# A change to a kernel

A Trainium2 kernel in raw Bass. Each change is traced through the code before it is run; then its result is given, and at the end why.

## The inputs

From the reference program:

~~~python
kernel_name = 'mk_gnn_resnorm_d4_gnn_r16_b71bc1'
~~~

The reference program's inputs, by name, type and shape:

~~~text
x: float32 [6250, 128]
src: int32 [106250]
dst: int32 [106250]
L0_gnn_lin_w: float32 [128, 128]
L0_gnn_lin_b: float32 [128]
L0_gnn_weight: float32 [3, 128, 128]
L0_gnn_w_ih: float32 [384, 128]
L0_gnn_w_hh: float32 [384, 128]
L0_gnn_b_ih: float32 [384]
L0_gnn_b_hh: float32 [384]
L1_gnn_hyperedge_weight: float32 [6250]
L1_gnn_W: float32 [128, 128]
L1_gnn_b: float32 [128]
L1_gnn_gamma: float32 [128]
L1_gnn_beta: float32 [128]
L2_gnn_kernel: float32 [128, 128]
L2_gnn_kernel1: float32 [128, 128]
L2_gnn_kernel2: float32 [128, 128]
L2_gnn_gamma: float32 [128]
L2_gnn_beta: float32 [128]
L3_gnn_We1: float32 [256, 128]
L3_gnn_be1: float32 [128]
L3_gnn_We2: float32 [128, 128]
L3_gnn_be2: float32 [128]
L3_gnn_Wn1: float32 [256, 128]
L3_gnn_bn1: float32 [128]
L3_gnn_Wn2: float32 [128, 128]
L3_gnn_bn2: float32 [128]
~~~

## The kernel

This version passes the check below. Parts that the changes do not touch are left out, as marked.

~~~python
import math
from contextlib import ExitStack
import concourse.bass as bass
from concourse import mybir
F32 = mybir.dt.float32
F32R = mybir.dt.float32r
F16 = mybir.dt.float16
BF16 = mybir.dt.bfloat16
I32 = mybir.dt.int32
I16 = mybir.dt.int16
U8 = mybir.dt.uint8
ALU = mybir.AluOpType
ACT = mybir.ActivationFunctionType
AX_X = mybir.AxisListType.X
P = 128
N = 6250
E = 106250
NB = (N + P - 1) // P
NBP = 52
NP = NBP * P
CB = 2
CN = CB * P
NODE_ITERS = NP // (2 * CN)
NC = 2 * NODE_ITERS
EC = 832
E_FULL = E // EC
CH = 8
NEAR_BLOCKS = 30
VB = NEAR_BLOCKS + 2 * NB
NEAR_FROM = NB - NEAR_BLOCKS
WINDOW = 4
T = -(-((E + VB * (P - 1)) // P) // (2 * CH)) * 2 * CH
# ... lines 33 to 37 left out
W = 132
SC = 16
EDGE_TILES = P * EC // P
PAD_NODE = NB * P
NODE_BITS = 13
TG = -(-T // P)
MASKB = 128
ST = 250
# ... lines 46 to 56 stand in the diff
SPOTS = 6
LOOPS = CHUNKS // SPOTS
EDGE_ROWS = P * EC // P
ROW_GROUPS = EDGE_ROWS // CH
ROW_PAIRS = ROW_GROUPS // 2
BESIDE = 18
assert CHUNKS == SPOTS * LOOPS and EDGE_ROWS == 2 * CH * ROW_PAIRS and GROUPS < LOOPS and BESIDE % 2 == 0
assert VB * P + P <= 1 << KEY_BITS and KEY_BITS + 13 < 31 and VB <= P
KT = 4
TURNS = NBP // KT
TW = KT * GW
ROW = NBP * GW
CELLS = GROUPS * P * ROW
assert CELLS % GW == 0 and CELLS & (1 << 17) - 1 == 0 and P * EC < 1 << 17
RING = 4
# ... lines 72 to 81 stand in the diff
RELAID = 2
KEPT = SL - RELAID
PIECES = []
for reach in (10, 11, 12):
    PIECES.append(-(-(E * GW * reach // N + (-256 if reach == 12 else 256)) // P) - KEPT * SLW - sum(PIECES))
PIECES.append(RELAID * SLW - sum(PIECES))
assert min(PIECES) > 8
SCATTER_ORDER = (0, 1, 3, 2)
UNITS = [SLW] * KEPT + [PIECES[k] for k in SCATTER_ORDER]
FIRST_ORDER = list(range(GROUPS - 2)) + [GROUPS - 1]
FIRST_LAST = GROUPS - 2
EXT_FROM = len(FIRST_ORDER) * TURNS
LAST_FROM = EXT_FROM + len(FIRST_ORDER)
FIRST_TURNS = LAST_FROM + TURNS
# ... lines 96 to 114 left out
def turns(eng, count, body, peeled=1):
    for i in range(peeled):
        body(i)
    with eng.Fori(peeled, count) as i:
        body(i)
def gnn(nc, d):
    ctx = ExitStack()
    with ctx:
# ... lines 123 to 132 left out
        lower_r, x_nm = sb_as("x_nm", "lower_r", [P, NBP, P])
        lower_late, x_fm = sb_as("x_fm", "lower_late", [P, NP])
        acc = sb("acc", [P, NBP * W])
        stage_r, stage = sb_as("stage", "stage_r", [P, NBP * W])
        tiles_r, big = sb_as("big", "tiles_r", [P, 2 * NP])
# ... lines 138 to 140 left out
        cell_at = sb("cell_at", [P, EC], I32)
        cell_val = sb("cell_val", [P, EC], F16)
        halves_of = big[:, NP + 14 * CN:NP + 14 * CN + NBP * 6].rearrange("p (b s) -> p b s", s=6)
        rows_r, rows = sb_as("rows", "rows_r", [P, 2 * CH, W])
# ... lines 145 to 152 left out
        ident_h = sb("ident_h", [P, P], BF16)
        ident_c = sb("ident_c", [P, P], F16)
        degree = sb("degree", [P, TURNS + 1, NBP])
# ... lines 156 to 162 left out
        small = sb("small", [P, 6, NBP])
# ... lines 164 to 166 left out
        mv = sb("mv", [P, NBP, 2])
# ... lines 168 to 180 left out
        ps = ctx.enter_context(nc.psum_tensor("ps", [P, 8, 512], F32))
        acc_nm = acc[:, :].rearrange("p (b w) -> p b w", w=W)
        stage_nm = stage[:, :].rearrange("p (b w) -> p b w", w=W)
        stage_rows = stage[:, 0:NP].rearrange("p (b f) -> p b f", f=P)
        upper_rows = stage_r[:, 0:NP].rearrange("p (b f) -> p b f", f=P)
# ... lines 186 to 196 left out
        edge_a = [acc[:, k * S8:(k + 1) * S8] for k in range(8)]
        edge_b = [big[:, k * S8:(k + 1) * S8] for k in range(6)]
        packed, dst_s, src_s, int_a = [edge_a[k][:, 0:EC].bitcast(I32) for k in range(4)]
        bins = edge_a[6][:, 0:EC]
# ... lines 201 to 207 stand in the diff
        tail = NP + 14 * CN
        EQ_W = SHIFTS * SLW
        eq = [big[:, tail + k * EQ_W // 2:tail + (k + 1) * EQ_W // 2].bitcast(BF16)[:, 0:SHIFTS * SLW]
              .rearrange("p (m c) -> p m c", c=SLW) for k in range(4)]
        assert SHIFTS * SLW <= EQ_W
# ... lines 213 to 216 left out
        assert h + 2 * MASKB + 32 <= 2 * NP and EQ_W % 2 == 0
# ... lines 218 to 220 left out
        def slab(n):
            return slice(n * SLW, (n + 1) * SLW)
        ahead = edge_a[3][:, 0:EC]
        place = edge_a[4][:, 0:EC]
        chunk = edge_a[5][:, 0:EC].bitcast(I32)
        col_v = edge_a[6][:, 0:EC].bitcast(I32)
        first = edge_a[7][:, 0:EC]
        extra_n, extra = edge_b[4][:, 0:EC], edge_b[5][:, 0:EC]
        tile_ge = big[:, NP + 6 * CN:NP + 6 * CN + TP]
        later_half = big[:, NP + 6 * CN + TP:NP + 6 * CN + TP + T // 2]
        far_half = big[:, NP + 6 * CN + TP + T // 2:NP + 6 * CN + TP + T]
        blk0_h = big[:, tail:tail + EC // 2].bitcast(F16)
        mask_h = [edge_b[2 + s][:, 0:EC // 2].bitcast(F16) for s in range(2)]
        assert 6 * CN + 2 * TP <= 14 * CN and EC <= TP
        slot_at, slot_val = gather_idx[:, 0:EC], local[:, 0:EC].bitcast(I32)
        hot_low, hot_block = onehot[:, 0:EXT_BLOCKS, :], onehot[:, EXT_BLOCKS:2 * EXT_BLOCKS, 0:NBP]
        pair_idx = sb("pair_idx", [P, TG], I32)
        pair_blk = sb("pair_blk", [P, TG])
        flag = sb("flag", [P, 1], I32)
        real_block = sb("real_block", [P, 1])
        early_need = sb("early_need", [1, ROW_PAIRS], I32)
# ... lines 242 to 250 stand in the diff
        limits, many = group_f[0:1, 0, 0:GROUPS - 1], group_f[0:1, 1, 0:GROUPS - 1]
        assert 4 * len(BACK) <= 2 * CH
        rows_flat = rows[:, :, :].rearrange("p t w -> p (t w)")
        onehot_flat = onehot[:, :, :].rearrange("p t e -> p (t e)")
        zeros_h = rows_flat.bitcast(F16)[:, 0:TW]
        zeros_b = rows_flat.bitcast(BF16)[:, 0:GW]
        tile32 = [big[:, s * TW:(s + 1) * TW] for s in range(3)] + [rows_flat[:, 0:TW]]
        tile_r = [tiles_r[:, s * TW:(s + 1) * TW] for s in range(3)] + [rows_r[:, 0:TW]]
        raw_on = [onehot_flat.bitcast(F16)[:, s * TW:(s + 1) * TW] for s in range(2)]
        raw_big = raw_on + [big[:, tail + s * TW // 2:tail + (s + 1) * TW // 2].bitcast(F16) for s in range(2)]
        att_rows = x_fm[:, TW:TW + KT * P]
        raw_att = raw_on + [x_fm[:, s * TW // 2:(s + 1) * TW // 2].bitcast(F16) for s in range(2)]
        assert 3 * TW <= NP and 2 * CH * W >= TW and tail + TW <= 2 * NP
        ext_cut = big[:, NP:NP + DX]
        flips = [ps[:, 2 * q:2 * q + 2, :].rearrange("p b f -> p (b f)").bitcast(F16)
                 .rearrange("p (j m c) -> p j m c", j=KT, m=KT) for q in range(2)]
        turned = [big[:, at:at + TW // 2].bitcast(F16).rearrange("p (j m c) -> p j m c", j=KT, m=KT)
                  for at in [tail - (3 - s) * TW // 2 for s in range(3)] + [tail + TW]]
        assert tail - 3 * TW // 2 >= NP + DX and tail + 3 * TW // 2 <= 2 * NP and len(turned) == RING
        weight_sums = degree[:, :, :].rearrange("p t k -> p (t k)")[:, 0:GROUPS * NBP]
        weights_at = NP + DX
        weights_of = [big[:, weights_at + k * GW:weights_at + (k + 1) * GW] for k in range(2)]
        weighed_to = [big[:, at:at + GW] for at in [weights_at + k * GW for k in range(2, 2 + RING)] + [tail + TW, tail + TW + GW]]
        assert weights_at + (2 + RING) * GW <= tail and tail + TW + 2 * GW <= 2 * NP
        pairs_at = weights_at + 2 * GW
        pair_rows, pair_f, pair_src = [big[:, at:at + TP].rearrange("p (g e) -> p g e", g=TG)
                                       for at in (pairs_at, pairs_at + TP, tail + TW)]
# ... lines 278 to 280 left out
        assert whole + 1 < TG and left == P // 2
        assert pairs_at + 2 * TP <= tail and tail + TW + TP <= 2 * NP
        beside_at = TW + KT * P
        x3_cols = degree[:, :, :].rearrange("p t k -> p (t k)")[:, 0:KT * P]
        p_rows = [cell_at.bitcast(F32)[:, 0:KT * P], big[:, 3 * TW:3 * TW + KT * P]]
        assert TW + KT * P + 4 * CH * P <= NP and KT * P <= EC and 3 * TW + KT * P <= NP
        edges = dram("edges", (P * EC, 1), I32)
        hyper_row = dram("hyper_row", (NP, 1))
        relay_at = dram("relay_at", (RELAID * SLE, 1), I32)
        relay_val = dram("relay_val", (RELAID * SLE, 1), F16)
        edges_half = dram("edges_half", (P * EC, 1), I32)
        edges_halves = dram("edges_halves", (P * EC, 1), I32)
        edge_rows = dram("edge_rows", (P, EDGE_ROWS * P))
        adj_t = dram("adj_t", (CELLS + P * EC, 1), F16)
        adj_s = dram("adj_s", (CELLS, 1), F16)
        ext_node = dram("ext_node", (DX + SL * P, 1), I32)
        table = dram("table", (NP, P))
        local_rows = dram("local_rows", (TP, P), BF16)
        degree_row = dram("degree_row", (NP, 1))
# ... lines 300 to 308 left out
        tile_landed = [sem(f"tile_landed{s}") for s in range(RING)]
        rows_opened = sem("rows_opened")
        made = {}
        def S(name):
            if name not in made:
                made[name] = sem(name)
            return made[name]
# ... lines 316 to 321 left out
        turned_stored = [S(f"turned_stored{s}") for s in range(RING)]
        after_first = [Count(S(f"turned_stored{s}"), 16 * -(-(FIRST_TURNS - s) // RING)) for s in range(3)]
# ... lines 324 to 328 left out
        def F(name, tag):
            return Count(S(name), NC * (CUT if name == "cut" else TURNED).index(tag))
# ... lines 331 to 339 left out
        def rest(out, value, cut):
            return nc.vector.tensor_tensor(out, value, cut, ALU.subtract)
# ... lines 342 to 349 left out
        ring_ohT = stage[:, 0:2 * CH * P].rearrange("p (t e) -> p t e", e=P)
        ring_e = stage[:, 2 * CH * P:4 * CH * P].rearrange("p (t e) -> p t e", e=P)
        targets_at = NP + (SLOTS + 2) * CH * P
        targets = [big[:, targets_at + k * CH * P // 2:targets_at + (k + 1) * CH * P // 2].bitcast(BF16) for k in range(2)]
        assert 6 * CH * P <= NBP * W and (SLOTS + 3) * CH * P + T // WINDOW <= NP
        pair_ring = [x_fm[:, beside_at + k * 2 * CH * P:beside_at + (k + 1) * 2 * CH * P] for k in range(2)] +             [big[:, NP + SLOTS * CH * P:NP + (SLOTS + 2) * CH * P], stage[:, 4 * CH * P:6 * CH * P]]
        row_ring = [big[:, NP + k * CH * P:NP + (k + 1) * CH * P] for k in range(SLOTS)]
        slot_table = rows_flat[32:33, CH * P:CH * P + T].bitcast(I32)
        need_table, span_table = [big[32:33, 2 * NP - (2 - k) * CHUNKS:2 * NP - (1 - k) * CHUNKS].bitcast(I32) for k in range(2)]
        HOTS = 3
        block_table = rows_flat[0:1, CH * P:CH * P + T].bitcast(I32)
        window_table = big[0:1, 2 * NP - T // WINDOW:2 * NP].bitcast(I32)
        hot_ring = [onehot[:, k * CH:(k + 1) * CH, :] for k in range(2)] + \
            [rows_flat[:, 0:CH * P].rearrange("p (t e) -> p t e", e=P)]
# ... lines 364 to 366 left out
        hid_added = Count(S("added"), 2 * CHUNKS)
        assert CH * P + T <= 2 * CH * W and 2 * CHUNKS <= T // WINDOW and GW <= EC and SPOTS % HOTS == 0 and SPOTS % 2 == 0
        assert SPOTS % SLOTS == 0 and 2 * SPOTS % 3 == 0
        r_rows = big[:, NP:2 * NP]
        q_nm = big[:, 0:NP]
# ... lines 372 to 377 left out
        def kept(eng, which):
            return [eng.snap(r, min_val=0, max_val=NB - 1) for r in block_regs[eng, which]]
# ... lines 380 to 412 left out
        inverse_rows = step_down[0:NBP, :]
# ... lines 414 to 417 left out
        def matrix_sp(p, sp):
# ... lines 419 to 428 left out
            def body(n, g, first_turn, i):
                for t in range(TURNS):
                    turn, s = first_turn + t + STEP * i, (first_turn + t) % RING
                    if MODES[p] == "fm":
                        wait(sp, S("cast_act"), turn - RING + 1)
                    wait(sp, S("cast_dve"), turn - RING + 1)
# ... lines 435 to 439 left out
                    sp.dma_start(raw_tile(p, s), tiles[bass.ds(g * P, P), t * TW:(t + 1) * TW]
# ... lines 441 to 451 left out
        def landed(eng, first_turn, t, i, step=STEP):
            turn = first_turn + t
            eng.wait_ge(tile_landed[turn % RING], 16 * (turn // RING + 1) + 16 * (step // RING) * i)
        ALL, HEAD, REST = (0, KT), (0, 1), (1, KT)
        def first_sp(sp):
            tiles = adj_t[0:CELLS, :].rearrange("(r c) a -> r (c a)", c=ROW)
            def load(turn, g, t, blocks):
                wait(sp, S("cast_act"), turn - RING + 1)
                wait(sp, S("turned"), turn - RING + 1)
                span = slice(blocks[0] * GW, blocks[1] * GW)
                sp.dma_start(raw_tile(0, turn % RING)[:, span], tiles[g * P:(g + 1) * P, t * TW:(t + 1) * TW][:, span]
                             ).then_inc(tile_landed[turn % RING], 16)
# ... lines 464 to 466 left out
            for n, g in enumerate(FIRST_ORDER):
# ... lines 468 to 471 left out
            for n, g in enumerate(FIRST_ORDER):
                load(EXT_FROM + n, g, TURNS - 1, REST)
            group_there(FIRST_LAST)
            for t in range(TURNS):
                load(LAST_FROM + t, FIRST_LAST, t, ALL)
            for s in range(RING):
                sp.wait_ge(turned_stored[s], 16 * -(-(FIRST_TURNS - s) // RING))
        def first_act(act):
            def cast(turn, more, blocks):
                wait(act, S("tile_used"), turn - RING + 1 + more)
                s, span = turn % RING, slice(blocks[0] * GW, blocks[1] * GW)
                nc.scalar.copy(tile_r[s][:, span], raw_tile(0, s)[:, span]).then_inc(S("cast_act"), 1)
            tiles_s = adj_s.rearrange("(r c) a -> r (c a)", c=ROW)
            def store(turn, more, g, t, blocks):
                act.wait_ge(S("cast_dve"), turn + 1 + more)
                out = tiles_s[t * P:(t + 1) * P, bass.ds(g * TW, TW)].rearrange("r (j m c) -> r j (m c)", j=KT, m=KT)
                span = slice(blocks[0] * P, blocks[1] * P)
                nc.scalar.dma_start(out[:, :, span], turned[turn % RING].rearrange("p j m c -> p j (m c)")[:, :, span]
                                    ).then_inc(turned_stored[turn % RING], 16)
# ... lines 491 to 498 left out
            def rows_behind(n, g, before, turn, i):
                landed(act, turn, 0, i, LOOPED)
                cast(turn, LOOPED * i, REST)
                if n == 0 and isinstance(i, int):
                    for back_by in (2, 1):
                        store(turn - back_by, 0, FIRST_ORDER[-1], TURNS - back_by, ALL if back_by == 2 else HEAD)
# ... lines 505 to 508 left out
            for t in range(TURNS):
                landed(act, LAST_FROM, t, 0)
                cast(LAST_FROM + t, 0, ALL)
                if t == 0:
                    store(LAST_FROM - 1, 0, FIRST_ORDER[-1], TURNS - 1, REST)
                if t >= 2:
                    store(LAST_FROM + t - 2, 0, FIRST_LAST, t - 2, ALL)
            for t in (TURNS - 2, TURNS - 1):
                store(LAST_FROM + t, 0, FIRST_LAST, t, ALL)
        def first_pe(pe):
            def products(out, s, k, m, start, stop):
                tile = tile_r[s][:, m * GW:m * GW + out.shape[1]]
                nc.tensor.matmul(out, upper_rows[:, k, :], tile, start=start, stop=False, skip_group_check=True)
                return nc.tensor.matmul(out, lower_rows[:, k, :], tile, start=False, stop=stop, skip_group_check=True)
            def turn_over(turn, more, blocks):
                wait(pe, S("cast_dve"), turn - 1 + more)
                raw = raw_tile(0, turn % RING)
# ... lines 526 to 530 left out
            def tiles_of(n, first_turn, i, blocks):
                for t in range(TURNS):
                    turn, s = first_turn + t + STEP * i, (first_turn + t) % RING
                    landed(pe, first_turn, t, i)
                    turn_over(first_turn + t, STEP * i, ALL if t < TURNS - 1 else HEAD if blocks == NB else ALL)
                    pe.wait_ge(S("cast_act"), turn + 1)
                    for m in range(KT):
                        k = KT * t + m
                        if k < blocks:
                            last = products(psum_fm(0, n), s, k, m, k == 0, k == blocks - 1)
                    last.then_inc(S("tile_used"), 1)
            def body(n, g, before, first_turn, i):
                wait(pe, S("group_out"), n - 1 + LOOPED * i)
                tiles_of(n, first_turn, i, NB)
            def rows_behind(n, g, before, turn, i):
                landed(pe, turn, 0, i, LOOPED)
                turn_over(turn, LOOPED * i, REST)
                wait(pe, S("group_out"), len(FIRST_ORDER) + n - 1 + LOOPED * i)
                pe.wait_ge(S("cast_act"), turn + 1 + LOOPED * i)
# ... lines 550 to 557 stand in the diff
            for b in range(EXT_BLOCKS):
                last = nc.tensor.transpose(ps[:, 5, b * P:(b + 1) * P], ext_cut[:, b * P:(b + 1) * P], ident[:, :])
# ... lines 560 to 566 stand in the diff
                wait(dve, turned_stored[turn % RING], 16 * (turn // RING) + stored_more)
                hold(dve)
                of = slice(*blocks)
                for j in range(KT):
                    last = nc.vector.tensor_scalar(turned[turn % RING][:, j, of, :].rearrange("p m c -> p (m c)"),
# ... lines 572 to 578 left out
            def body(n, g, before, first_turn, i):
                for t in range(TURNS):
                    turned_out(first_turn + t, STEP * i, 16 * (STEP // RING) * i, g, t, ALL if t < TURNS - 1 else HEAD)
                    if t == 2 and not (n == 0 and isinstance(i, int)):
                        group_out(n - 1, before, first_turn + STEP * i)
            def rows_added(n, g, turn, i):
# ... lines 585 to 587 left out
                w = P if n == len(FIRST_ORDER) - 1 else GW
                block = acc[:, bass.ds(g * GW, w)]
                nc.vector.tensor_tensor(block, psum_fm(0, len(FIRST_ORDER) + n)[:, 0:w], block, ALU.add
                                        ).then_inc(S("group_out"), 1)
            def rows_behind(n, g, before, turn, i):
                turned_out(turn, LOOPED * i, 16 * (LOOPED // RING) * i, g, TURNS, REST)
# ... lines 594 to 597 left out
            nc.vector.tensor_copy(ext_cut, psum_fm(0, len(FIRST_ORDER) - 1)[:, P:P + DX]).then_inc(S("ext_cut"), 1)
            group_out(len(FIRST_ORDER) - 1, FIRST_ORDER[-1], EXT_FROM)
            split_ext(dve, 0)
            first_pass_ext(dve, rows_behind)
            rows_added(len(FIRST_ORDER) - 1, FIRST_ORDER[-1], LAST_FROM - 1, 0)
            g = FIRST_LAST
            for t in range(TURNS):
                turned_out(LAST_FROM + t, 0, 0, g, t, ALL)
            group_out(2 * len(FIRST_ORDER), g, FIRST_TURNS)
            dve.wait_ge(S("cast_dve"), FIRST_TURNS)
            chain(dve)(nc.vector.tensor_reduce(small[:, 4, :], degree[:, 0:TURNS, :].rearrange("p t k -> p k t"), AX_X, ALU.add))
        def matrix_act(p, act):
            def weighed(n, g, first_turn, i):
                for t in range(TURNS):
                    turn, s = first_turn + t + STEP * i, (first_turn + t) % RING
                    wait(act, S("tile_used"), turn - RING + 1)
                    act.sem_inc(S("act_held"), 1)
                    for m in range(KT):
                        if n == 0 and KT * t + m == NB:
# ... lines 617 to 649 left out
            def body(n, g, first_turn, i):
                for t in range(TURNS):
                    turn, s = first_turn + t + STEP * i, (first_turn + t) % RING
                    landed(act, first_turn, t, i)
                    wait(act, S("tile_used"), turn - RING + 1)
                    nc.scalar.copy(tile_r[s][:, 0:TW // 2], raw_tile(p, s)[:, 0:TW // 2]).then_inc(S("cast_act"), 1)
                    if p == SCALED and n == 0 and t == 8:
                        act.wait_ge(S("inverse_turned"), 1)
                        nc.scalar.copy(inverse_rows, ps[0:NBP, 0, 0:P]).then_inc(S("inverse_turned"), 1)
# ... lines 659 to 673 left out
        def matrix_pe(p, pe):
            mode = MODES[p]
            def body(n, g, first_turn, i):
                wait(pe, S("group_out"), groups_before(p) + n - 1 + LOOPED * i)
                for t in range(TURNS):
                    turn, s = first_turn + t + STEP * i, (first_turn + t) % RING
                    if p == SCALED and n == 0 and t == 7:
                        pe.wait_ge(S("inverse_done"), 2)
                        nc.tensor.transpose(ps[0:NBP, 0, 0:P], small[:, 5, :], ident[:, :]).then_inc(S("inverse_turned"), 1)
                    if p == SCALED and n == 0 and t == 10:
                        pe.wait_ge(S("pair_values"), 1)
                        for b in range(TG):
                            nc.tensor.transpose(ps[:, 1 + b // 4, (b % 4) * P:(b % 4 + 1) * P], pair_f[:, b, :], ident[:, :])
                        for b in range(whole):
                            nc.tensor.transpose(ps[:, 3 + b // 4, (b % 4) * P:(b % 4 + 1) * P], pair_src[:, b, :], ident[:, :])
# ... lines 689 to 695 stand in the diff
                                pe.wait_ge(S("weighed_first"), 1)
                            elif m == 0 or n == 0 and k == NB:
                                pe.wait_ge(S("cast_dve"), turn + 1)
                        elif m == 0:
# ... lines 700 to 702 left out
                        if n == 0 and k == NB:
# ... lines 704 to 706 left out
                                for b in range(EXT_BLOCKS):
                                    last = nc.tensor.transpose(ps[:, 5, b * P:(b + 1) * P], ext_cut[:, b * P:(b + 1) * P],
                                                               ident[:, :])
                                last.then_inc(S("ext_flipped"), 1)
# ... lines 711 to 726 stand in the diff
                    if mode == "att" and n > 0 and t == 6:
                        p_products(n - 1 + LOOPED * i)
            def x3_flips(q):
                pe.wait_ge(S("att_steps"), ATT_STEPS * q + ATT_STEPS)
# ... lines 731 to 733 left out
            def p_products(q):
                pe.wait_ge(S("x3_kept"), 2 * q + 2)
                wait(pe, S("p_kept"), q - 1)
                for b in range(KT):
                    last = nc.tensor.matmul(p_sums[:, b * P:(b + 1) * P], x3_cols[:, b * P:(b + 1) * P], w_e1[:, 0:P],
                                            start=True, stop=True, skip_group_check=True)
# ... lines 740 to 744 left out
        def split_ext(dve, p):
# ... lines 746 to 748 left out
            rest(lower_of(p)[:, NB:NBP, :].rearrange("p b f -> p (b f)"), ps[:, 5, 0:DX], ext_cut)
            nc.vector.tensor_copy(upper_rows[:, NB:NBP, :].rearrange("p b f -> p (b f)"), ext_cut
                                  ).then_inc(S("ext_kept"), 1)
        def matrix_dve(p, dve):
            mode = MODES[p]
            def group_out(n, g, used, i=0):
# ... lines 755 to 765 left out
                nc.vector.tensor_copy(acc[:, bass.ds(g * KT * W, KT * W)].rearrange("p (a b w) -> p a b w", a=2, w=W)[:, :, :, 0:AW],
# ... lines 767 to 797 left out
            def weight_inverse():
                one = chain(dve)
                one(nc.vector.memset(small[:, 5, :], 0.0))
                one(nc.vector.tensor_reduce(small[:, 5, 0:NB], weight_sums.rearrange("p (g b) -> p b g", b=NBP)[:, 0:NB, :],
# ... lines 802 to 815 left out
            row_parts = ((slice(0, P), slice(0, whole)), (slice(0, left), slice(whole, whole + 1)))
# ... lines 817 to 832 left out
            def keep_ext():
# ... lines 834 to 839 left out
                nc.vector.tensor_copy(stage_nm[:, NB, 0:AW], ps[:, q, AW:2 * AW])
                nc.vector.tensor_copy(stage_nm[:, NB + 1:NBP, 0:AW], ps[:, q + 1, 0:2 * AW].rearrange("p (b w) -> p b w", w=AW)
                                      ).then_inc(S("ext_kept"), 1)
            def weighed(n, g, first_turn, t, i):
# ... lines 844 to 846 left out
                for m in WEIGHED[p][t % 2]:
                    if KT * t + m < NB:
                        out = weighed_to[RING + t // 2 % 2 if m == KT - 1 else (first_turn + t) % RING]
                        nc.vector.scalar_tensor_tensor(out, raw_tile(p, (first_turn + t) % RING)[:, m * GW:(m + 1) * GW],
                                                       1.0, weights_of[n % 2], ALU.mult, ALU.mult,
                                                       accum_out=weight_sums[:, bass.ds(g * NBP + KT * t + m, 1)])
            def body(n, g, first_turn, i):
                for t in range(TURNS):
                    turn, s = first_turn + t + STEP * i, (first_turn + t) % RING
                    landed(dve, first_turn, t, i)
                    if mode == "att":
                        for m in range(KT):
# ... lines 859 to 862 left out
                            if n == 0 and KT * t + m == NB - 1:
# ... lines 864 to 866 left out
                    else:
                        if p in WEIGHED:
                            weighed(n, g, first_turn, t, i)
                        wait(dve, S("tile_used"), turn - RING + 1)
# ... lines 871 to 895 left out
        class Spot:
# ... lines 897 to 913 left out
            def rows(self):
# ... lines 915 to 927 left out
        def rows_pool(pool):
# ... lines 929 to 937 left out
            for k in range(ROW_PAIRS):
# ... lines 939 to 944 left out
                to = pair_ring[k % 2 + 2 * (k >= BESIDE)]
# ... lines 946 to 1008 left out
        def edge_pe(pe):
            def sums_of(spot):
# ... lines 1011 to 1014 left out
                for g in range(2):
                    wait(pe, S("added"), 2 * (spot.u - 2) + g + 1)
                    nc.tensor.matmul(ps[:, 2 * h + g, :], ident_h[:, :], blank, start=True, stop=True,
                                     skip_group_check=True)
# ... lines 1019 to 1028 left out
            def body(spot):
# ... lines 1030 to 1035 left out
                for g in range(2):
                    wait(pe, S("edge_pre"), 2 * spot.u + g - 3 + 1)
                    for u in range(4 * g, 4 * g + 4):
                        last = nc.tensor.matmul(spot.q_bank(g)[:, (u % 4) * P:(u % 4 + 1) * P], ring_ohT[:, h * CH + u, :],
                                                q_nm[:, bass.ds(blk[u] * P, P)], start=True, stop=True,
                                                skip_group_check=True)
# ... lines 1042 to 1050 left out
        def edge_dve(dve):
# ... lines 1052 to 1072 left out
            def add_of(spot, g):
                window = kept(dve, f"window{spot.par}")
                wait(dve, S("summed"), 2 * spot.u + g + 1)
                wait(dve, S("added"), 2 * spot.u + g)
                dst = acc[:, bass.ds(window[g] * P, WINDOW * P)]
                nc.vector.tensor_tensor(dst, ps[:, 2 * spot.par + g, :], dst, ALU.add).then_inc(S("added"), 1)
# ... lines 1079 to 1121 left out
        def stats_dve(dve, c, added, sem):
            wait(dve, added, c + 1)
# ... lines 1124 to 1203 left out
        def tmp(j, s):
            return big[:, NP + (2 * j + s) * CN:NP + (2 * j + s + 1) * CN]
        def tmp_acc(j, s):
            return acc[:, (2 * j + s) * CN:(2 * j + s + 1) * CN]
        def zero_cells(act, out, g, name):
            nc.scalar.dma_start(out[g * P * ROW:(g + 1) * P * ROW, :].rearrange("(p k c) a -> p k (c a)", p=P, k=TURNS),
                                zeros_h.unsqueeze(1).to_broadcast([P, TURNS, TW])).then_inc(S(name), 16)
        block = ctx.enter_context(nc.Block())
        def x_in(sp):
            sp.dma_start(x_nm[:, 0:NB - 1, :], d["x"][0:(NB - 1) * P, :].rearrange("(b p) f -> p b f", p=P)).then_inc(S("x_in"), 16)
            sp.dma_start(x_nm[0:N - (NB - 1) * P, NB - 1, :], d["x"][(NB - 1) * P:N, :]).then_inc(S("x_in"), 16)
        @block.sync
        def _(sp):
            def edges_load(view, name, landed_on):
                full = (SL - 1) * SLE
                rows_full = (E - full) // SLW
# ... lines 1220 to 1225 left out
                sp.dma_start(slabs(view)[rows_full:rows_full + 1, SL - 1, 0:E - full - rows_full * SLW],
                             d[name][full + rows_full * SLW:E].rearrange("(p c) -> p c", p=1)).then_inc(S(landed_on), 16)
# ... lines 1228 to 1252 left out
            sp.dma_start(hyper_row[N:EXT, :].rearrange("(p c) a -> p (c a)", p=1), zeros_h[0:1, 0:2 * (EXT - N)].bitcast(F32))\
                .then_inc(S("ext_moved"), 16)
            sp.wait_ge(S("cells_ready"), 1)
            begins = [KEPT * SLE + P * sum(PIECES[0:k]) for k in range(len(PIECES))]
# ... lines 1257 to 1260 left out
            late = slice(KEPT * SLW, EC)
# ... lines 1262 to 1265 left out
            for k, w in enumerate(PIECES):
                of = slice(P * sum(PIECES[0:k]), P * sum(PIECES[0:k + 1]))
                to = slice(KEPT * SLW + sum(PIECES[0:k]), KEPT * SLW + sum(PIECES[0:k + 1]))
                for cells, kept in ((cell_at, relay_at), (cell_val, relay_val)):
                    sp.dma_start(cells[:, to], kept[of, :].rearrange("(p c) a -> p (c a)", c=w)).then_inc(S("relaid"), 16)
# ... lines 1271 to 1275 left out
            for p in range(GRU_LAYERS):
                if p == 0:
                    first_sp(sp)
                    sp.wait_ge(S("ext_stored"), 16 * (SL + EXT_BLOCKS))
                    sp.dma_start(hyper_row[EXT:NP, :].rearrange("(k p) a -> p (k a)", p=P), ext_w[:, :],
# ... lines 1281 to 1320 left out
            full = NB - 1
# ... lines 1322 to 1325 left out
            wait(sp, out_rows, NB)
# ... lines 1327 to 1330 left out
        def _(pool):
            step = Steps(pool, "const_steps", 0)
            step(nc.gpsimd.memset(ident[:, :], 0.0))
            shifts = [(out, n, base_at) for far in range(1, len(BACK) + 1)
                      for out, n, base_at in ((back, far - 1, far), (back, len(BACK) + far - 1, far - P),
                                              (fwd, far - 1, -far), (fwd, len(BACK) + far - 1, P - far))]
            def shifted(out, n, base_at):
                return nc.gpsimd.affine_select(out=out[:, n, :], in_=ident[:, :], compare_op=ALU.not_equal, fill=1.0,
                                               base=base_at, pattern=[[-1, P]], channel_multiplier=1)
# ... lines 1340 to 1346 stand in the diff
            for of in shifts[2:]:
                step(shifted(*of))
            step(nc.gpsimd.affine_select(out=ident[:, :], in_=ident[:, :], compare_op=ALU.not_equal, fill=1.0,
                                         base=0, pattern=[[-1, P]], channel_multiplier=1))
            step(nc.gpsimd.tensor_copy(ident_h[:, :], ident[:, :]))
# ... lines 1352 to 1376 left out
            step(nc.gpsimd.iota(ext_f[:, 4:7], pattern=[[1, EXT_BLOCKS]], base=NB, channel_multiplier=NBP,
                                allow_small_or_imprecise_dtypes=True))
            nc.gpsimd.iota(ext_i[:, 4:7], pattern=[[P, EXT_BLOCKS]], base=EXT % GW, channel_multiplier=1
# ... lines 1380 to 1382 left out
            with pool.If(pool.value_load(flag[0:1, 0:1], min_val=0, max_val=E)):
                for r, out in enumerate((edges_half, edges)):
                    pool.wait_ge(S("addr_ready"), r + 1)
                    def scatter(i, r=r, out=out):
                        turn = EC // SC * r + i
# ... lines 1388 to 1396 left out
                    with pool.Fori(0, EC // SC) as i:
                        scatter(i)
                    if r == 0:
                        nc.gpsimd.dma_start(packed, edges_half.rearrange("(p c) a -> p (c a)", c=EC))\
# ... lines 1401 to 1467 left out
        def _(act):
# ... lines 1469 to 1477 left out
            blank = (NP - NEAR_TO) // (P * KT)
            nc.scalar.dma_start(table[NEAR_TO:NP, :].rearrange("(p a c) f -> p a (c f)", a=blank, p=P),
# ... lines 1480 to 1503 left out
            def h0(i):
                for s in range(2):
# ... lines 1506 to 1508 left out
                    nc.scalar.copy(tmp(0, s), x_nm[:, bslice(c), :].rearrange("p b f -> p (b f)")).then_inc(S("cut"), 1)
# ... lines 1510 to 1552 left out
            for i in range(NODE_ITERS):
                wait(act, Q("gru_upper", 2), i + 1)
                nc.scalar.copy(upper_rows[:, i * 2 * CB:(i + 1) * 2 * CB, :].rearrange("p b f -> p (b f)"),
                               big[:, NP + i % 2 * 4 * P:NP + (i % 2 + 1) * 4 * P]).then_inc(Q("gru_copied", 2).sem, 1)
# ... lines 1557 to 1640 left out
            turns(act, NODE_ITERS, scores)
# ... lines 1642 to 1657 left out
            def out_deviation(c):
                wait(act, out_mv, real_blocks(c)[-1] + 1)
                of = slice(real_blocks(c)[0], real_blocks(c)[-1] + 1)
# ... lines 1661 to 1675 left out
        def _(pe):
            def targets_before():
                nc.tensor.matmul(ps[:, 3, 0:SL], back[:, 0, :], last_dst, start=True, stop=True, skip_group_check=True)
                return nc.tensor.matmul(ps[:, 3, 1:SL], back[:, len(BACK), :], last_dst[:, 0:SL - 1], start=False, stop=True,
                                        skip_group_check=True)
# ... lines 1681 to 1686 left out
            with pe.If(pe.value_load(flag[0:1, 0:1], min_val=0, max_val=E)):
# ... lines 1688 to 1701 left out
            def carry(lo, hi, asked):
# ... lines 1703 to 1708 left out
                for n in range(lo, hi):
                    last = nc.tensor.matmul(ps[:, 3, n:n + 1], carry_row[:, n * P:(n + 1) * P], ones[0:1, 0:1],
# ... lines 1711 to 1728 left out
            def opened(bank, w):
                nc.tensor.matmul(ps[:, bank, 0:w], ident_h[:, :], zeros_b[:, 0:w], start=True, stop=True,
                                 skip_group_check=True)
            def added(bank, of, stationary, moving):
                return nc.tensor.matmul(ps[:, bank, of], stationary, moving, start=False, stop=True,
                                        skip_group_check=True)
            for n in range(SL):
                if n == 1:
                    carry(2, 6, 6)
                    carry(6, 8, 8)
# ... lines 1739 to 1762 stand in the diff
                    last = added(6 + n % 2, slice(0, w), back[:, k, :], spill[:, k * SLW:k * SLW + w])
                last.then_inc(S("spill_added"), 1)
            pe.wait_ge(S("cells_ready"), SL)
            pe.wait_ge(S("weights_in"), 80)
# ... lines 1767 to 1792 left out
            def h0(i):
                for s in range(2):
                    c = 2 * i + s
                    flip_pe("_h0x", pe, tmp(0, s), c, s, F("cut", "_h0x"))
# ... lines 1797 to 1800 left out
            turns(pe, NODE_ITERS, h0, peeled=2)
# ... lines 1802 to 1825 left out
            for p in range(GRU_LAYERS):
# ... lines 1827 to 1847 left out
                turns(pe, NODE_ITERS, gru, peeled=2)
# ... lines 1849 to 1852 left out
            for k in range(EXT_BLOCKS):
                last = nc.tensor.matmul(ps[:, 2, 0:NBP], hot_low[:, k, :], hot_block[:, k, :], start=k == 0,
# ... lines 1855 to 1874 left out
            turns(pe, NODE_ITERS, hyper_product)
# ... lines 1876 to 1880 left out
            turns(pe, NODE_ITERS, hyper_rows)
            end_stage(pe, nc.tensor)
            nc.tensor.transpose(ps[:, 0, 0:P], w_e2, ident[:, :]).then_inc(S("e2_flipped"), 1)
            for c in range(NC):
                pe.wait_ge(S("act_normed" if c % 2 else "normed"), NBP // 2 + (c // 2 + 1) * CB)
# ... lines 1886 to 1959 left out
        def _(dve):
            for view in (dst_s, src_s):
                nc.vector.memset(view[:, slab(SL - 1)], PAD_NODE).then_inc(S("padded"), 1)
            nc.vector.memset(x_nm[:, NB - 1:NBP, :], 0.0).then_inc(S("padded"), 1)
# ... lines 1964 to 2035 left out
            def span_of(lo, hi):
                return slice(lo * SLW, hi * SLW)
            def carry(lo, hi, asked):
                dve.sem_inc(S("sums_asked"), 1)
                dve.wait_ge(S("sums_given"), asked)
                to = slice(lo * P + 1, hi * P + 1)
                carried_in = carry_in[:, 0:(hi - lo) * P]
                step(nc.vector.tensor_copy(carried_in, ps[0:1, 2, 0:(hi - lo) * P]))
                step(nc.vector.tensor_tensor_scan(carry_row[:, to], ones_row[0:1, 0:(hi - lo) * P], carried_in,
                                                  carry_row[:, lo * P:lo * P + 1] if lo else 0.0, ALU.mult, ALU.max))
                dve.sem_inc(S("sums_asked"), 1)
                dve.wait_ge(S("sums_given"), asked + 1)
            def keys(lo, hi):
# ... lines 2049 to 2052 left out
                step(nc.vector.tensor_scalar(chunk[:, of], ahead[:, of], -1.0 / RUN, 0.001, ALU.mult, ALU.add))
                step(nc.vector.scalar_tensor_tensor(place[:, of], chunk[:, of], -float(RUN), ahead[:, of], ALU.mult, ALU.subtract))
                step(nc.vector.tensor_scalar(prod[:, of], place[:, of], 0.0, float(RUN), ALU.is_lt, ALU.mult))
# ... lines 2056 to 2063 left out
            def halo(n):
                dve.wait_ge(S("halo_given"), n + 1)
                nc.vector.tensor_copy(keyx[:, n, SLW:KEYS], ps[:, n % 2, 0:HALO]).then_inc(S("halo_kept"), 1)
# ... lines 2067 to 2071 left out
            def same_keys(n, meanwhile=None):
                for r in range(TRIES):
                    done = TRIES * n + r
                    if meanwhile and r == TRIES - 3:
                        meanwhile()
                    wait(dve, S("same_used"), done - 3)
                    behind = keyx[:, n, SHIFTS * r + 1:SHIFTS * r + 1 + SLW]
                    nc.vector.tensor_tensor(eq[done % 4], own_keys(n).unsqueeze(1).to_broadcast([P, SHIFTS, SLW]),
                                            bass.AP(behind.tensor, behind.offset, [behind.ap[0], [1, SHIFTS], [1, SLW]]),
                                            ALU.is_equal).then_inc(S("same_ready"), 1)
            ee_i, behind_lo = prod.bitcast(I32), chunk
            behind_hi = ahead
            t_a, t_b, t_c = edge_a[0][:, 0:EC], place, prod
            t_ai, t_bi, t_ci = [t.bitcast(I32) for t in (t_a, t_b, t_c)]
            def cells(out, at_col, at_row, of):
                step(nc.vector.tensor_scalar(t_ai[:, of], at_row[:, of], P - 1, None, ALU.bitwise_and))
                step(nc.vector.tensor_scalar(t_bi[:, of], at_row[:, of], 7, None, ALU.logical_shift_right))
                step(nc.vector.scalar_tensor_tensor(t_c[:, of], t_ai[:, of], float(NBP), t_bi[:, of], ALU.mult, ALU.add))
                step(nc.vector.tensor_scalar(t_ai[:, of], at_col[:, of], 9, None, ALU.logical_shift_right))
                step(nc.vector.scalar_tensor_tensor(t_b[:, of], t_ai[:, of], float(P * NBP), t_c[:, of], ALU.mult, ALU.add))
# ... lines 2092 to 2109 left out
            def columns(lo, hi, asked):
                of, at = span_of(lo, hi), slice(lo, hi)
# ... lines 2112 to 2118 left out
                step(nc.vector.tensor_scalar(extra_ends[:, at], extra_base[:, at], float(EXT - 1), None, ALU.add))
# ... lines 2120 to 2122 left out
                step(nc.vector.scalar_tensor_tensor(prod[:, of], ahead[:, of], -float(RUN), prod[:, of], ALU.is_le, ALU.mult))
# ... lines 2124 to 2152 left out
            for n in range(SL):
# ... lines 2154 to 2158 left out
                    extra_chunks(1, SL)
                    columns(1, SL, 10)
                halo(n)
                same_keys(n, first_slab_extras if n == 0 else None)
                if n == 0:
# ... lines 2164 to 2170 stand in the diff
                dve.wait_ge(S("spill_added"), n + 1)
                step(nc.vector.scalar_tensor_tensor(first[:, slab(n)], ps[:, 6 + n % 2, 0:SLW], 0.0, scan[:, slab(n)],
                                                    ALU.is_equal, ALU.mult))
                cells(cell_at, col_v, src_s, slab(n))
                dve.sem_inc(S("cells_ready"), 1)
# ... lines 2176 to 2185 left out
            behind_near, far, key_i = edge_a[0][:, 0:EC], col_v.bitcast(F32), ahead.bitcast(I32)
            near_all, far_before, from_far = tiny[0:1, 10:11], first, edge_b[4][:, 0:EC]
            middle, backward = edge_b[4][:, 0:EC], edge_b[5][:, 0:EC].bitcast(I32)
# ... lines 2189 to 2198 left out
            def counted_all(counted, flags, given):
# ... lines 2200 to 2204 left out
                step(nc.vector.tensor_scalar(extra_ends[:, 0:1], extra_to[:, SL - 1:SL], -1.0, float(P * EC), ALU.mult, ALU.add))
# ... lines 2206 to 2212 left out
            middle_at, far_at = (NEAR_BLOCKS + NB - 1) * P, (NEAR_BLOCKS + NB) * P
# ... lines 2214 to 2239 left out
            turns(dve, NODE_ITERS, h0_split)
# ... lines 2241 to 2249 left out
            turns(dve, VB // 2, count_block)
# ... lines 2251 to 2291 left out
            step(nc.vector.scalar_tensor_tensor(node_ai, node_ai, float(P * NBP), ext_f[:, 4:7], ALU.mult, ALU.add))
# ... lines 2293 to 2331 left out
            for p in range(GRU_LAYERS):
# ... lines 2333 to 2374 left out
                if last_layer:
                    nc.vector.memset(x_nm[:, NB - 1:NBP, :], 0.0).then_inc(S("padded"), 1)
# ... lines 2377 to 2391 left out
            def split_late(i):
                cut = big[:, NP + i % 2 * 4 * P:NP + (i % 2 + 1) * 4 * P]
# ... lines 2394 to 2399 left out
                upper(cut, x_of).then_inc(Q("gru_upper", 2).sem, 1)
# ... lines 2401 to 2551 left out
~~~

## The check

Each version is built for the chip and then run in the instruction-level simulator with its race detector on. The run must end, and the outputs must be finite and agree with the reference within bounds. A version can fail by a data race, a semaphore race, a deadlock, NaN or inf, wrong values, a read of memory that it has not written, or a refusal by the build. The simulator fills memory that was never written with NaN and refuses most reads of bytes that still belong to an earlier tile.

## Change 1, to the kernel above

~~~diff
--- before.py
+++ after.py
@@ -46,11 +46,12 @@
 NST = N // ST
 EPS = 1e-5
 GRU_LAYERS = 3
-RUN = 289
+RUN = 417
 HALO = RUN - 1
 EXT = NB * P
 EXT_BLOCKS = NBP - NB
-assert (E - 1) // RUN <= NP - EXT
+LIVE = NBP - 1
+assert (E - 1) // RUN <= LIVE * P - EXT
 GROUPS = 13
 GW = NP // GROUPS
 NEAR_TO, MIDDLE_TO = (NEAR_RANKS - 1) * GW, (MIDDLE_RANKS - 1) * GW
@@ -72,10 +73,13 @@
 SL = 8
 SLW = EC // SL
 SLE = P * SLW
-SHIFTS = 12
+SHIFTS = 13
 TRIES = HALO // SHIFTS
+KEYS = SLW + HALO
+BANK = 512
+OVER = max(KEYS - BANK, 0)
 BACK = [min(SLW, HALO - d * SLW) for d in range(-(-HALO // SLW))]
-assert HALO % SHIFTS == 0 and TRIES % 4 == 0 and RUN > SLW and SL * SLE == P * EC
+assert HALO + SLW - SHIFTS <= BANK and 4 * SLW + OVER <= BANK and HALO % SHIFTS == 0 and TRIES % 4 == 0 and RUN > SLW and SL * SLE == P * EC
 ZEROED = [(GROUPS - 1, 0, 1), (2, 3, 4, 5), (6, 7, 8, 9, 10, 11)]
 PASS_TURNS = GROUPS * TURNS
 AW = P + 2
@@ -201,7 +205,6 @@
         slot_addr = edge_a[7][:, 0:EC].bitcast(I32)
         ee, ones_row, scan, prod, pos0 = [edge_b[k][:, 0:EC] for k in range(5)]
         mask = edge_b[5][:, 0:EC // 4].bitcast(U8)
-        KEYS = SLW + HALO
         keyx = stage[:, NBP * W - SL * KEYS:NBP * W].rearrange("p (s c) -> p s c", s=SL)
         spill = big[:, 6 * S8:6 * S8 + HALO]
         assert 6 * S8 + HALO <= NP
@@ -242,9 +245,9 @@
         row_last = sb("row_last", [1, ROW_PAIRS])
         raw_w = stage[:, 0:10 * P].rearrange("p (m f) -> p m f", f=P)
         tr_w = stage[:, 10 * P:16 * P].rearrange("p (m f) -> p m f", f=P)
-        carry_row = stage[0:1, 16 * P:16 * P + SL * P + 1]
-        carry_in = stage[0:1, 16 * P + SL * P + 1:16 * P + SL * P + 1 + 4 * P]
-        assert 16 * P + SL * P + 1 + 4 * P <= NBP * W - SL * KEYS
+        carry_row = rows[:, :, :].rearrange("p t w -> p (t w)")[0:1, TW // 2:TW // 2 + SL * P + 1]
+        carry_in = stage[0:1, 16 * P:16 * P + 4 * P]
+        assert 16 * P + 4 * P <= NBP * W - SL * KEYS and TW // 2 + SL * P + 1 <= 2 * CH * W
         extra_to, first_dst, extras, extra_base, extra_ends, last_dst = [slab_f[:, k, :] for k in range(6)]
         fwd = onehot[:, 0:2 * len(BACK), :]
         back = onehot[:, 2 * len(BACK):4 * len(BACK), :]
@@ -550,8 +553,8 @@
                 if n == 0:
                     pe.wait_ge(S("ext_kept"), 1)
                 out = psum_fm(0, len(FIRST_ORDER) + n)[:, 0:P if n == len(FIRST_ORDER) - 1 else GW]
-                for m in range(1, KT):
-                    last = products(out, turn % RING, NB + m - 1, m, m == 1, m == KT - 1)
+                for m in range(1, 1 + LIVE - NB):
+                    last = products(out, turn % RING, NB + m - 1, m, m == 1, m == LIVE - NB)
                 last.then_inc(S("tile_used"), 1)
             first_pass(pe, body)
             pe.wait_ge(S("ext_cut"), 1)
@@ -560,7 +563,7 @@
             last.then_inc(S("ext_flipped"), 1)
             first_pass_ext(pe, rows_behind)
             wait(pe, S("group_out"), 2 * len(FIRST_ORDER) - 1)
-            tiles_of(2 * len(FIRST_ORDER), LAST_FROM, 0, NBP)
+            tiles_of(2 * len(FIRST_ORDER), LAST_FROM, 0, LIVE)
         def first_dve(dve):
             def turned_out(turn, more, stored_more, g, t, blocks):
                 wait(dve, S("turned"), turn + 1 + more)
@@ -689,7 +692,7 @@
                         last = nc.tensor.transpose(ps[:, 3 + whole // 4, (whole % 4) * P:(whole % 4) * P + left],
                                                    pair_src[0:left, whole, :], ident[0:left, 0:left])
                         last.then_inc(S("pair_flipped"), 1)
-                    for m in range(KT):
+                    for m in range(min(KT, LIVE - KT * t)):
                         k = KT * t + m
                         if mode == "att":
                             if n == 0 and k == NB - 1:
@@ -711,16 +714,16 @@
                             pe.wait_ge(S("ext_kept"), p + 1)
                         if mode == "fm":
                             tile = tile_r[s][:, m * GW:(m + 1) * GW]
-                            cut = P if n == 0 and k >= NB else GW
+                            cut = GW if n else P if k >= NB else GW - (NBP - LIVE) * P
                             nc.tensor.matmul(psum_fm(p, n)[:, 0:cut], upper_rows[:, k, :], tile[:, 0:cut],
                                              start=k == 0, stop=False, skip_group_check=True)
                             last = nc.tensor.matmul(psum_fm(p, n)[:, 0:cut], lower_of(p)[:, k, :], tile[:, 0:cut],
-                                                    start=False, stop=k == NBP - 1, skip_group_check=True)
+                                                    start=False, stop=k == LIVE - 1, skip_group_check=True)
                             continue
                         tile = tile32[s][:, m * GW:(m + 1) * GW]
-                        for j in range(1 if n == 0 and k >= NB else KT):
+                        for j in range(KT if n else 1 if k >= NB else KT - (NBP - LIVE)):
                             last = nc.tensor.matmul(psum_nm(p, n, j), tile[:, j * P:(j + 1) * P], stage_nm[:, k, 0:AW],
-                                                    start=k == 0 and j % 2 == 0, stop=k == NBP - 1, skip_group_check=True)
+                                                    start=k == 0 and j % 2 == 0, stop=k == LIVE - 1, skip_group_check=True)
                     last.then_inc(S("tile_used"), 1)
                     if mode == "att" and n > 0 and t == 4:
                         x3_flips(n - 1 + LOOPED * i)
@@ -1340,7 +1343,7 @@
             for of in shifts[0:2]:
                 step(shifted(*of))
             step(nc.gpsimd.memset(ones[:, :], 1.0))
-            step(nc.gpsimd.memset(rows[:, :, :], 0.0))
+            step(nc.gpsimd.memset(rows_flat[:, 0:TW // 2], 0.0))
             step(nc.gpsimd.iota(slabs(ee), pattern=[[SLE, SL], [1, SLW]], base=0, channel_multiplier=SLW,
                                 allow_small_or_imprecise_dtypes=True))
             pool.sem_inc(S("consts"), 1)
@@ -1739,24 +1742,31 @@
                     extra_sums(1, SL, 10)
                 halo(n)
                 pe.wait_ge(S("same_ready"), TRIES * n + 1)
-                opened(4 + n % 2, 4 * SLW)
+                opened(4 + n % 2, 4 * SLW + OVER)
                 if n == 0:
-                    opened(6, KEYS)
-                def same_keys(i, n=n):
+                    opened(6, KEYS - OVER)
+                def same_keys(i, n=n, last_one=False):
                     for u in range(4):
                         r = 4 * i + u
                         pe.wait_ge(S("same_ready"), TRIES * n + r + 1)
                         for m in range(0, SHIFTS, 4):
-                            added(4 + n % 2, slice(0, 4 * SLW), ident_h[:, :], eq[u][:, m:m + 4, :].rearrange("p m c -> p (m c)"))
+                            to = min(m + 4, SHIFTS)
+                            added(4 + n % 2, slice(0, (to - m) * SLW), ident_h[:, :], eq[u][:, m:to, :].rearrange("p m c -> p (m c)"))
                         for m in range(SHIFTS):
-                            last = added(6 + n % 2, bass.ds(SHIFTS * r + m + 1, SLW), ident_h[:, :], eq[u][:, m, :])
+                            over = SHIFTS * r + m + 1 + SLW - BANK if last_one else 0
+                            if over > 0:
+                                added(4 + n % 2, slice(4 * SLW, 4 * SLW + over), ident_h[:, :], eq[u][:, m, SLW - over:SLW])
+                                last = added(6 + n % 2, slice(BANK + over - SLW, BANK), ident_h[:, :], eq[u][:, m, 0:SLW - over])
+                            else:
+                                last = added(6 + n % 2, bass.ds(SHIFTS * r + m + 1, SLW), ident_h[:, :], eq[u][:, m, :])
                         last.then_inc(S("same_used"), 1)
-                turns(pe, TRIES // 4, same_keys)
+                turns(pe, TRIES // 4 - 1, same_keys)
+                same_keys(TRIES // 4 - 1, last_one=True)
                 if n == 0:
                     extra_sums(0, 1, 5)
                 pe.wait_ge(S("spill_ready"), n + 1)
                 if n < SL - 1:
-                    opened(6 + (n + 1) % 2, KEYS)
+                    opened(6 + (n + 1) % 2, KEYS - OVER)
                 for k, w in enumerate(BACK):
                     if n < SL - 1:
                         added(6 + (n + 1) % 2, slice(0, w), back[:, len(BACK) + k, :], spill[:, k * SLW:k * SLW + w])
@@ -2164,7 +2174,8 @@
                     columns(0, 1, 5)
                     dve.wait_ge(S("edges_stored"), 16)
                 dve.wait_ge(S("same_used"), TRIES * (n + 1))
-                nc.vector.tensor_copy(spill, ps[:, 6 + n % 2, SLW:KEYS]).then_inc(S("spill_ready"), 1)
+                nc.vector.tensor_copy(spill[:, 0:HALO - OVER], ps[:, 6 + n % 2, SLW:KEYS - OVER])
+                nc.vector.tensor_copy(spill[:, HALO - OVER:HALO], ps[:, 4 + n % 2, 4 * SLW:4 * SLW + OVER]).then_inc(S("spill_ready"), 1)
                 after = ps[:, 4 + n % 2, 0:4 * SLW].rearrange("p (m c) -> p c m", c=SLW)
                 step(nc.vector.tensor_reduce(first[:, slab(n)], after, AX_X, ALU.add))
                 step(nc.vector.tensor_scalar(cell_val[:, slab(n)], first[:, slab(n)], 1.0, None, ALU.add))
~~~

### Trace

1. The diff in order.
 - Constants: RUN 289 to 417, so HALO = 416; LIVE = 51 bounds the extra nodes.
 - SHIFTS 12 to 13; KEYS = 104 + 416 = 520; BANK, OVER = 8; a longer assert.
 - KEYS is removed from the body, which moves the base of `keyx` in `stage`.
 - `carry_row` moves from `stage` to `rows`; `carry_in` moves within `stage`.
 - First pass PE: extra rows and the last group stop at block 50.
 - `matrix_pe`: trip count, cut widths and `stop` follow LIVE.
 - Pool: the `rows` memset shrinks to 0:TW // 2.
 - PE slabs: banks 4/5 gain columns 416:424, banks 6/7 open 512 columns, and the last four tries are peeled.
 - DVE: `spill` is filled by two copies.

2. Do the constants build? NB = 49, SLW = 104, TRIES = 416 / 13 = 32, a multiple of 4. HALO + SLW - SHIFTS = 507 <= 512; 4 * 104 + 8 = 424 <= 512. (E - 1) // 417 = 254, and 51 * 128 - 6272 = 256, so it holds. BACK becomes [104, 104, 104, 104], and `assert 4 * len(BACK) <= 2 * CH` gives 16 <= 16. All close, the last exactly.

3. Space in `stage` and `big`. `stage` has 52 * 132 = 6864 columns; `keyx` takes 8 * 520 = 4160, from 2704. `tr_w` ends at 2048 and `carry_in` at 2560. `eq` takes 4 * 676 = 2704 columns from tail = 10240, ending at 12944; the definition of h is left out, but if it follows `eq`, 12944 + 256 + 32 = 13232 <= 13312. `spill` needs 6 * S8 + 416 <= 6656, with 8 * S8 <= 6864, so at most 5564. These fit.

4. `carry_row` in `rows`: TW // 2 = 1024, end 1024 + 1025 = 2049 <= 2112. Does the Pool memset race with the DVE scan there? The memset now covers only 0:1024, so the bytes are disjoint. Do readers of zeros still find them? `zeros_h` is 2048 fp16, which is exactly 1024 fp32 words; `zeros_b` is 256 words. The scan writes from lo * P + 1, so element 0 needs its own writer; in the old version it lay in `stage`, outside the `rows` memset, so its writer was not this memset and must be in left-out lines using the name. `block_table` and `tile32[3]` take these bytes later, after the cells are built. No printed line reads a zero beyond 1024.

5. The compare operand: `behind` starts at 13 * r + 1. For r = 31 it starts at 404, and 12 + 103 further reaches 519, inside 520. `halo` fills SLW:KEYS, 416 columns from one bank. For r = 0 the reach is 1 to 116. Bounds close.

6. The PE loop. m takes 0, 4, 8, 12; `to` is 4, 8, 12, 13, so widths are 416, 416, 416, 104. The last group lands in the first 104 columns, and the DVE reduction over 0:416 adds the four columns anyway, so the thirteenth shift is counted once.

7. Does a looped try cross the bank? `turns(pe, TRIES // 4 - 1, ...)` runs i = 0 to 6, r up to 27: end 13 * 27 + 13 + 104 = 468. The peeled call has r = 28 to 31. r = 30 ends at 507. r = 31: m = 4 ends at 512, over = 0; m = 5 gives over = 1; m = 12 gives over = 8. For over = 8 the start is 416; the main part goes to 416:512 with eq columns 0:96, the rest to 416:424 of bank 4/5 with eq columns 96:104. For over = 1, start 409, main 409:512, one column to 416. The mapping is position - 512 + 416 in each case. An odd bf16 start is legal under the Trainium skill's element alignment rule (SBUF).

8. Do those added columns accumulate onto opened bits? `opened(4 + n % 2, 4 * SLW + OVER)` writes zeros to 0:424 with start=True, and `opened(6..., 512)` the full bank. Later matmuls use start=False. The Trainium skill states that a start matmul clears the bank's bits and sets those it writes (PSUM), so the sums begin at zero. `last` is assigned in both branches, and `same_used` still reaches 32 * (n + 1).

9. The `spill` copies. DVE waits `same_used` 32 * (n + 1), then copies 408 columns from 104:512 of bank 6/7 and 8 from 416:424 of bank 4/5: positions 104 to 519, 416 in all. Only the second copy increments. Could PE read the first part unfinished? ScalarE and VectorE queues are strict FIFO in the Trainium skill (PSUM), and its VectorE account has the next op wait for the pipe to empty, so the second completion follows the first. PE then opens bank 6 + (n + 1) % 2, last read by DVE at n - 1, before that slab's own keys. Bank 4 + n % 2 is rewritten at n + 2 only after a later `same_ready`. No bank conflict appears. PE's reads of `spill` for slab n precede `same_used` of n + 1, so the overwrite is ordered.

10. Do DVE and PE still meet? `meanwhile` runs at r = 29; PE then can consume what is ready. `same_keys` waits done - 3 uses, satisfied by earlier tries. `extra_sums(0, 1, 5)` stays after all tries. No cycle from the peeling.

11. Rounding of chunks: 1 / 417 = 0.0024 exceeds the 0.001 nudge, and a wrong nearest choice is repaired by the `is_lt` term with RUN. This closes.

12. LIVE in the first pass: `range(1, 3)` uses blocks 49 and 50, stop at m = 2. `tiles_of(..., LIVE)` stops at k = 50, and `blocks == NB` is false, so the turn-over stays ALL. Block 51 holds no extra node, since at most 254 exist.

13. `matrix_pe`: t = 12 gives min(4, 3) = 3 trips, k = 48 to 50; stop at 50. With n = 0, cut is 384 for k < 49 and 128 beyond; j runs 3 then 1. Who writes block 51 of the result? Nobody in that pass: `keep_ext` copies `ps[:, q + 1, 0:2 * AW]`, whose columns 130:260 keep older bank data. Is that unwritten memory? The printed early phases fill the banks widely: flips cover banks 0 to 3, 4 and 5 are opened to 424, 6 and 7 to 512. So the read is stale but written. It then reaches block 51 of `upper_rows` or `stage_nm`, which no contraction with k < 51 reads. Fp16 count bits viewed as fp32 are finite. Whether a left-out statistic reads the output block 51 is not visible; it is beyond the NB real blocks.

14. The eight `back` and eight `fwd` blocks fill `onehot` 0:16; the shifts are generated from len(BACK), and the first two are now back[0] and back[4], used by `targets_before`.

15. Forecast: no printed line leads to a failure. The riskiest access is the stale block 51 read in PSUM, of bytes that step 13 finds written and finite, and `range(min(KT, LIVE - KT * t))` keeps block 51 out of `matrix_pe`'s contraction over k; next is the split at the bank end, closed by the index arithmetic of step 7.

Verdict before the run: it passes the check (chance of passing: 77 in 100).

### Result

The version passed the check. It also gave the right result on a Trainium2 chip.

## Why change 1 passed

A near version failed with a data race:

~~~text
RaceCondition: Single-core race (core 0)
WRITE(rows) without proper synchronization with prior op WRITE(rows) which is DVE instruction #8, but this WRITE is only synchronized with DVE instructions through #0.
Prior Instruction I-42590 : DVE Memset out=[dt.float32@rows_set+1024:[[2112, 1], [1, 1]]] mode=Const constant=0 
Current Instruction I-5379 :  PL Memset wait:S[const_steps]>=4 out=[dt.float32@rows_set:[[2112, 128], [1, 2112]]] mode=Const constant=0  update:S[const_steps]++1
~~~

From that version to this one:

~~~diff
--- before.py
+++ after.py
@@ -1344,5 +1344,5 @@
                 step(shifted(*of))
             step(nc.gpsimd.memset(ones[:, :], 1.0))
-            step(nc.gpsimd.memset(rows[:, :, :], 0.0))
+            step(nc.gpsimd.memset(rows_flat[:, 0:TW // 2], 0.0))
             step(nc.gpsimd.iota(slabs(ee), pattern=[[SLE, SL], [1, SLW]], base=0, channel_multiplier=SLW,
                                 allow_small_or_imprecise_dtypes=True))
~~~

The easiest place to break was the move of `carry_row` into `rows`. It now starts at column `TW // 2`. GW = 6656 / 13 = 512, so TW = 2048 and the row covers columns 1024 to 2048 of partition 0.

The near version still had Pool clear all of `rows`. Its message names the pair. A DVE memset wrote one element on one partition at `rows_set+1024`, which is element 0 of `carry_row`. Pool instruction I-5379 wrote 128 by 2112 elements from `rows_set`, ordered with DVE only "through #0", while the other write is DVE instruction #8. The rule comes from the message: two engines' writes to the same bytes need an ordering, and none existed here.

In this version the line `step(nc.gpsimd.memset(rows_flat[:, 0:TW // 2], 0.0))` stops at column 1023. The two writes share no byte, so no wait is needed between them. The printed users of the zeros still fit: `zeros_h` is 2048 fp16 values, exactly 1024 fp32 columns, and `zeros_b` needs 256.

The DVE memset that sets element 0 stands in left-out lines; only the message shows it. Before the change `carry_row` lay in `stage`, out of reach of that Pool memset.

The trace in hindsight. Step 4 decided it: it set columns 1024 to 2049 (end exclusive) against the memset's 0:1024. It asked about "the DVE scan", but also inferred a separate writer of element 0 in left-out lines, and the message confirms that writer as a DVE memset.

Step 9 is false in "the next op wait for the pipe to empty". The Trainium skill on VectorE says that the gap is no data-visibility fence and that an op which is not held starts earlier. That page does not settle that the first `spill` copy is finished when the second increments. The simulator reported no race there, and the chip run gave the right result.

Step 1 gives a false reason where it says that removing `KEYS` from the body moves the base of `keyx`: the formula only moved to the top, and the base moves because `HALO` grew from 288 to 416.

Step 3 assumed where h begins, and step 13 left the statistics over block 51 open. The pass shows that neither broke the check.

To carry over. When a buffer moves into a region that another engine clears, compare the cleared columns with every write to the buffer at its new place, a one-element seed included. If they overlap, look for an ordering between the two engines.
